# A change to a kernel

A Trainium2 kernel in raw Bass. Each change is traced through the code before it is run; then its result is given, and at the end why.

## The inputs

The reference program's inputs, by name, type and shape:

~~~text
x: float32 [32, 512, 64, 64]
L0_conv_conv1_w: float32 [128, 512]
L0_conv_bn1_g: float32 [128]
L0_conv_bn1_b: float32 [128]
L0_conv_bn1_m: float32 [128]
L0_conv_bn1_v: float32 [128]
L0_conv_q_w: float32 [64, 128]
L0_conv_bnq_g: float32 [64]
L0_conv_bnq_b: float32 [64]
L0_conv_bnq_m: float32 [64]
L0_conv_bnq_v: float32 [64]
L0_conv_k_w: float32 [16, 128]
L0_conv_v_w: float32 [32, 128]
L0_conv_bnv_g: float32 [32]
L0_conv_bnv_b: float32 [32]
L0_conv_bnv_m: float32 [32]
L0_conv_bnv_v: float32 [32]
L0_conv_emb: float32 [16, 15, 15]
L0_conv_bn2_g: float32 [128]
L0_conv_bn2_b: float32 [128]
L0_conv_bn2_m: float32 [128]
L0_conv_bn2_v: float32 [128]
L0_conv_conv3_w: float32 [512, 128]
L0_conv_bn3_g: float32 [512]
L0_conv_bn3_b: float32 [512]
L0_conv_bn3_m: float32 [512]
L0_conv_bn3_v: float32 [512]
~~~

## The kernel

This version passes the check below. Parts that the changes do not touch are left out, as marked.

~~~python
from contextlib import ExitStack
import concourse.bass as bass
from concourse import mybir
F32 = mybir.dt.float32
BF16 = mybir.dt.bfloat16
ALU = mybir.AluOpType
ACT = mybir.ActivationFunctionType
AX_X = mybir.AxisListType.X
P = 128
EPS = 1e-5
GROUPS = 32
R = 15
PAD = (R - 1) // 2
BY, BX = 8, 8
PIX = BY * BX
WY, WX = BY + R - 1, BX + R - 1
WIN = WY * WX
NT = 4
LASTW = WIN - (NT - 1) * P
NPART = 3
SPLIT = [(0, 0), (1, 0), (2, 0), (0, 1), (1, 1), (0, 2)]
CHUNK = 1024
STAT_STEPS = [4, 5, 6, 7, 9, 10, 11, 12]
GN_AFTER = {13: "gmean", 14: "gvar", 15: "bias1"}
ROWS = 2
PARTS = BY // ROWS
POOL_TILES = [1, 2, 4, 6, 8, 10, 12, 13]
EXP_AFTER = 3
SUM_AFTER = 1
VECTOR_PART = 1
WGEN_AT = [0, 3, 6, 9]
def front_order():
    return ["c0", "c1", "q0", "k0", "c2", "q1", "k1", "c3", "q2", "k2", "q3", "k3"]
def lambda_order(with_stats):
    order = []
    for i in range(16):
        if i < 15:
            order += [f"w{i + 1}.{part}" for part in range(PARTS)]
        if with_stats and i in GN_AFTER:
            order.append(GN_AFTER[i])
    return order
LEAD = [f"w0.{part}" for part in range(PARTS)] + ["cl"]
LEAD_AT = {12: 1, 13: 1, 14: 1, 15: 2}
def output_order(with_lead):
    order, lead = [], list(LEAD)
    for n in range(16):
        order.append(f"o{n // 4}.{n % 4}")
        for _ in range(LEAD_AT.get(n, 0) if with_lead else 0):
            order.append(lead.pop(0))
    return order
def lambda_block(nc, x, w1, bn1, wq, bnq, wk, wv, bnv, emb, bn2, w3, bn3, out):
    B, C, H, W = x.shape
    N = H * W
    CT = C // P
    MID = w1.shape[0]
    QC = wq.shape[0]
    DK = wk.shape[0]
    DV = wv.shape[0]
    HEADS = QC // DK
    KV = DV + DK
    NCH = N // CHUNK
    HALF = 512
    NBY, NXB = H // BY, W // BX
    XQ = 2
    NQ = NXB // XQ
    NBLK = NBY * XQ
    UNITS = NQ * NT
    assert MID == P and HEADS * DV == P and DV == 32 and NCH == 4 and CT == 4 and NQ == 4
    XM = (H + 2 * PAD + BY - 1) // BY
    WPAD = W + 2 * PAD
    PT = N // P
    CPG = C // GROUPS
    KC = LASTW + DK
    ECOLS = WX + BX
    EOFF = BX * WY
# ... lines 76 to 78 left out
    with ctx:
        def sb(name, shape, dt=F32):
            return ctx.enter_context(nc.sbuf_tensor(name, shape, dt))
        def sem(name):
            return ctx.enter_context(nc.semaphore(name))
        X = sb("X", [P, NCH, CT, CHUNK])
        region = sb("region", [P, 2 * NBLK * HEADS * PIX])
        Q = sb("Q", [len(SPLIT) * DK, HEADS, N], BF16)
        h2 = sb("h2", [P, N])
        V = sb("V", [P, NT, NXB, NBY * DV])
        vX = sb("vX", [W, BY, XM, DV])
        vD = nc.dram_tensor("v_windows", (WPAD, WY, NBY * DV), F32, kind="Internal").ap()
        vS = sb("vS", [P, PT, DV])
        kS = sb("kS", [P, PT, DK])
        T = sb("T", [P, CHUNK])
        w1T = sb("w1T", [P, CT, MID])
        w1e = sb("w1e", [P, CT, MID])
        w3T = sb("w3T", [P, CT, P])
        wqT = sb("wqT", [P, QC])
        wkvT = sb("wkvT", [P, KV])
        grp = sb("grp", [P, P])
        ident = sb("ident", [P, P])
        qD = nc.dram_tensor("q_parts", (QC, NPART, N), BF16, kind="Internal").ap()
# ... lines 102 to 107 left out
        psc = sb("psc", [P, 8])
        pbi = sb("pbi", [P, 8])
# ... lines 110 to 124 left out
        Wt = region[:, :].rearrange("p (u b n) -> p u b n", u=2, n=HEADS * PIX)
        h1 = region[:, 0:2 * CHUNK].rearrange("p (u n) -> p u n", u=2)
        q0 = region[0:QC, 2 * CHUNK:2 * CHUNK + N // 2].bitcast(BF16)
        q12 = region[QC:2 * QC, 2 * CHUNK:2 * CHUNK + N].bitcast(BF16).rearrange("p (a n) -> p a n", a=2)
        r1 = region[QC:2 * QC, 2 * CHUNK + N:4 * CHUNK + N].rearrange("p (u n) -> p u n", u=2)
        Qv = Q[:, :, :].rearrange("p h (yb yo xb xo) -> p h xb yb yo xo", yo=BY, xb=NXB, xo=BX)
        h2v = h2[:, :].rearrange("p (y x) -> p y x", x=W)
        Vv = V[:, :, :, :].rearrange("p t xb (yb v) -> p t xb yb v", v=DV)
        o = 0
        w1r = region[:, o:o + C]; o += C
        w3r = region[:, o:o + CT * P].rearrange("p (t n) -> p t n", t=CT); o += CT * P
        wqr = region[0:QC, o:o + MID]; o += MID
        wkvr = region[0:KV, o:o + MID]; o += MID
        vbb = region[0:DV, o:o + P]; o += P
        NE = len(SPLIT) * DK
        RR = R * R
# ... lines 141 to 146 left out
        ring = [ctx.enter_context(nc.psum_tensor(f"ring{i}", [P, CHUNK], F32)) for i in range(3)]
        acc = [ctx.enter_context(nc.psum_tensor(f"acc{i}", [P, HALF], F32)) for i in range(2)]
# ... lines 149 to 186 left out
        setup_zero = sem("setup_zero")
        half_relu = sem("half_relu")
        pool_out = sem("pool_out")
        w_by_act = sem("w_by_act")
        w_by_dve = sem("w_by_dve")
        half_done = sem("half_done")
        h2_ready = sem("h2_ready")
        out_ready = sem("out_ready")
        dve_link = sem("dve_link")
        HEAD = 1
        N_VOUT = -(-WY // BY)
        VEC_TILES = [n for n in range(NCH * CT) if n not in POOL_TILES]
        W_ACT = (PARTS - 1) * UNITS + 1
        NPOOL, NVEC = len(POOL_TILES), len(VEC_TILES)
        GN_USES = ["gmean", "gvar", "bias1"]
        FRONT = front_order()
        LAM = lambda_order(True)
        LAM_END = lambda_order(False)
        OUT = output_order(True)
        OUT_END = output_order(False)
        FIRST = len(GN_USES + FRONT + LEAD)
        PER = len(LAM) + len(FRONT) + len(OUT)
        assert PER % 3 == 0
        class Uses:
            def __init__(self, order, start, it):
                self.order, self.it = order, it
                self.at = {name: n for n, (name, _b) in enumerate(order)}
                self.start = start
            def slot(self, name):
                return (self.start + self.at[name]) % 3
            def full(self, name):
                return self.it * (PER // 3) + (self.start + self.at[name]) // 3 + 1
            def before(self, name):
                n = self.at[name] - 3
                return self.order[n] if n >= 0 else None
# ... lines 222 to 242 left out
        def images(order, b):
            return [(name, b) for name in order]
        def uses_before_loop():
            return Uses(images(GN_USES + FRONT + LEAD, 0), 0, 0)
        def uses_in_loop(b):
            order = [(name, b + 1 if name in GN_USES else b) for name in LAM] + images(FRONT, b + 1)
            return Uses(order + [(name, b + 1 if name in LEAD else b) for name in OUT], FIRST, b)
        def uses_after_loop():
            return Uses(images(LAM_END + OUT_END, B - 1), FIRST, B - 1)
        block = ctx.enter_context(nc.Block())
        @block.sync
        def _(sp):
            def load_x(b, j):
                sp.dma_start(X[:, j, :, :], xv[b, :, :, j * CHUNK:(j + 1) * CHUNK]).then_inc(x_in[j], 16)
            def store_q(b, j):
                sp.wait_ge(qparts_ready, b * NCH + j + 1)
                cols = slice(j * CHUNK, (j + 1) * CHUNK)
                sp.dma_start(qD[:, 0, cols], q0[:, cols]).then_inc(q_out, 16)
                sp.dma_start(qD[:, 1:NPART, cols], q12[:, :, cols]).then_inc(q_out, 16)
            def spread(b):
                sp.wait_ge(vx_ready, b * BY + BY)
                for a in range(0, WY, BY):
                    n = min(BY, WY - a)
# ... lines 266 to 273 left out
                row = NBY * DV
                for t in range(NT):
                    n = P if t < NT - 1 else LASTW
                    p0 = 0 if t < NT - 1 else DK
                    src = bass.AP(vD.tensor, t * P * row, [[row, n], [BX * WY * row, NXB], [1, row]])
                    sp.dma_start(V[p0:p0 + n, t, :, :], src).then_inc(v_in, 16)
            def during_lambda(b, last):
                if not last:
                    for j in range(NCH):
                        sp.wait_ge(out_done[j], b * (16 * CT) + HEAD)
                        load_x(b + 1, j)
            def during_output(b):
                for j in range(NCH):
                    for t in range(CT):
                        n = j * CT + t
                        if n in POOL_TILES:
                            sp.wait_ge(pool_out, b * NPOOL + HEAD + POOL_TILES.index(n) + 1)
                        else:
                            sp.wait_ge(out_ready, b * NVEC + VEC_TILES.index(n) + 1)
                        sp.dma_start(ov[b, :, t, j * CHUNK:(j + 1) * CHUNK],
                                     X[:, j, t, :]).then_inc(out_done[j], 16)
            def reload(b, j):
                sp.dma_start(X[:, j, :, :], xv[b, :, :, j * CHUNK:(j + 1) * CHUNK]).then_inc(res_in[j], 16)
            for j in range(NCH):
                sp.sem_inc(out_done[j], HEAD)
# ... lines 299 to 301 left out
            sp.dma_start(wqr, wq).then_inc(setup_in, 16)
            sp.dma_start(wkvr[0:DV, :], wv).then_inc(setup_in, 16)
            sp.dma_start(wkvr[DV:KV, :], wk).then_inc(setup_in, 16)
            for g in range(len(SPLIT)):
                sp.dma_start(emb6[g * DK:(g + 1) * DK, :], emb.rearrange("k a b -> k (a b)")).then_inc(setup_in, 16)
# ... lines 307 to 319 left out
            for x0 in (0, PAD + W):
                for a in range(0, WY, BY):
                    n = min(BY, WY - a)
                    sp.dma_start(vD[x0:x0 + PAD, a:a + n, :],
                                 vX[0:PAD, 0:n, 0:NBY, :].rearrange("x r m v -> x r (m v)")).then_inc(setup_vd, 16)
            sp.wait_ge(setup_vd, 2 * N_VOUT * 16)
            for j in range(NCH):
# ... lines 327 to 342 left out
            for j in range(NCH):
                sp.wait_ge(out_done[j], e * (16 * CT) + HEAD)
                reload(e, j)
            during_output(e)
            for j in range(NCH):
                sp.wait_ge(out_done[j], B * 16 * CT + HEAD)
        N_SETUP_IN = 16 * (5 + len(SPLIT) + 16 + 4 * CT)
        @block.tensor
        def _(pe):
            def take(u, name):
                s = u.slot(name)
                prior = u.before(name)
                if prior:
                    pe.wait_ge(*moved(*prior))
                return ring[s], ring_full[s]
            def gn_product(u, b, name):
                if name == "gmean":
                    pe.wait_ge(stats_ready, b * 2 + 1)
                    dst, full = take(u, name)
                    nc.tensor.matmul(dst[:, 0:CT], grp[:, :], mv[:, :, 0], start=True, stop=True).then_inc(full, 1)
                elif name == "gvar":
                    pe.wait_ge(stats_ready, b * 2 + 2)
                    dst, full = take(u, name)
                    nc.tensor.matmul(dst[:, 0:CT], grp[:, :], gve[:, :], start=True, stop=True).then_inc(full, 1)
                else:
                    pe.wait_ge(w1e_ready, b + 1)
                    dst, full = take(u, name)
                    for c in range(CT):
                        last = nc.tensor.matmul(dst[:, 0:1], w1e[:, c, :], gmean[:, c:c + 1],
                                                start=(c == 0), stop=(c == CT - 1))
                    last.then_inc(full, 1)
            def front(u, b):
                for name in FRONT:
                    kind, j = name[0], int(name[1])
                    if kind == "c":
                        if j == 0:
                            for i in range(NCH):
                                pe.wait_ge(x_in[i], b * 16 + 16)
                        dst, full = take(u, name)
                        for hh in range(CHUNK // HALF):
                            for c in range(CT):
                                last = nc.tensor.matmul(dst[:, hh * HALF:(hh + 1) * HALF], w1e[:, c, :],
                                                        X[:, j, c, hh * HALF:(hh + 1) * HALF],
                                                        start=(c == 0), stop=(c == CT - 1))
                        last.then_inc(full, 1)
                    elif kind == "q":
                        pe.wait_ge(h1_ready, b * NCH + j + 1)
                        dst, full = take(u, name)
                        for hh in range(CHUNK // HALF):
                            last = nc.tensor.matmul(dst[0:QC, hh * HALF:(hh + 1) * HALF], wqT[:, :],
                                                    h1[:, j % 2, hh * HALF:(hh + 1) * HALF], start=True, stop=True)
                        last.then_inc(full, 1)
                    else:
                        dst, full = take(u, name)
                        for i in range(CHUNK // P):
                            last = nc.tensor.matmul(dst[:, i * KV:(i + 1) * KV], h1[:, j % 2, i * P:(i + 1) * P],
                                                    wkvT[:, :], start=True, stop=True)
                        last.then_inc(full, 1)
            def weights(u, i, part):
                q, t = divmod(i, NT)
                dst, full = take(u, f"w{i}.{part}")
                n = HEADS * NBLK
                for k in range(ROWS * BX):
                    yo, xo = part * ROWS + k // BX, k % BX
                    if t < NT - 1:
                        e0 = EOFF + t * P - xo * WY - yo
                        lhsT = Epad[:, e0:e0 + P]
                    else:
                        lhsT = Elast[:, yo * BX + xo, :]
                    last = nc.tensor.matmul(dst[:, k * n:(k + 1) * n], lhsT,
                                            Qv[:, :, XQ * q:XQ * (q + 1), :, yo, xo],
                                            start=(k * n % HALF == 0), stop=True, skip_group_check=True)
                last.then_inc(full, 1)
            def lead(u, b, name):
                if name == "cl":
                    pe.wait_ge(soft_ready, b * NCH + NCH)
                    dst, full = take(u, name)
                    for i in range(PT):
                        last = nc.tensor.matmul(dst[0:DK, 0:DV], kS[:, i, :], vS[:, i, :],
                                                start=(i == 0), stop=(i == PT - 1))
                    last.then_inc(full, 1)
                else:
                    if name == LEAD[0]:
                        pe.wait_ge(q_in, b * (16 * len(SPLIT)) + 16 * len(SPLIT))
                    weights(u, 0, LEAD.index(name))
            def lam(u, b, with_stats):
                pe.wait_ge(whole_sum, b * NVEC + HEAD)
                pe.wait_ge(cl_ready, b + 1)
                pe.wait_ge(v_in, b * (16 * NT) + 16 * NT)
                for i in range(UNITS):
                    q, t = divmod(i, NT)
                    k = P if t < NT - 1 else KC
                    pe.wait_ge(w_by_act, b * W_ACT + (PARTS - 1) * (i + 1) + 1)
                    if i:
                        pe.wait_ge(w_by_dve, b * (UNITS - 1) + i)
                    if i == NT - 1:
                        pe.wait_ge(content_ready, b + 1)
                    for blk in range(NBLK):
                        if i < UNITS - 1 and blk in WGEN_AT:
                            weights(u, i + 1, WGEN_AT.index(blk))
                        xbi, yb = divmod(blk, NBY)
                        if t == 0 and yb == 0:
                            pe.wait_ge(h2_ready, b * NXB + HEAD + max(XQ * (q - 1) + xbi + 1, 0))
                        for h in range(HEADS):
                            last = nc.tensor.matmul(acc[xbi][h * DV:(h + 1) * DV, yb * PIX:(yb + 1) * PIX],
                                                    Vv[0:k, t, XQ * q + xbi, yb, :],
                                                    Wt[0:k, (i + 1) % 2, blk, h * PIX:(h + 1) * PIX],
                                                    start=(t == 0 and yb == 0), stop=(t == NT - 1),
                                                    skip_group_check=True)
                        if yb == NBY - 1:
                            last.then_inc(half_done, 1)
                    if with_stats and i in GN_AFTER:
                        gn_product(u, b + 1, GN_AFTER[i])
            def output(u, b, order):
                pe.wait_ge(h2_ready, b * NXB + HEAD + NXB)
                for name in order:
                    if name in LEAD:
                        lead(u, b + 1, name)
                        continue
                    j, t = (int(a) for a in name[1:].split("."))
                    dst, full = take(u, name)
                    for hh in range(CHUNK // HALF):
                        n0 = j * CHUNK + hh * HALF
                        last = nc.tensor.matmul(dst[:, hh * HALF:(hh + 1) * HALF], w3T[:, t, :],
                                                h2[:, n0:n0 + HALF], start=True, stop=True)
                    last.then_inc(full, 1)
            pe.wait_ge(setup_scaled, 1)
            pe.wait_ge(setup_pool, 3)
            for c in range(CT):
                nc.tensor.matmul(ring[0][:, c * P:(c + 1) * P], w1r[:, c * P:(c + 1) * P], ident[:, :],
                                 start=True, stop=True)
# ... lines 474 to 477 left out
            nc.tensor.matmul(ring[1][:, QC:QC + KV], wkvr, ident[0:KV, 0:KV], start=True, stop=True)
            nc.tensor.matmul(ring[1][:, P:P + DV], vbb, ident[0:DV, 0:DV], start=True, stop=True).then_inc(setup_pe, 1)
            u = uses_before_loop()
            for name in GN_USES:
# ... lines 482 to 492 left out
            output(u, B - 1, OUT_END)
        def move_weights(engine_copy, u, i, part):
            m = P if i % NT < NT - 1 else KC
            n = ROWS * BX
            src = ring[u.slot(f"w{i}.{part}")][0:m, :].rearrange("m (k h b) -> m h b k", k=n, h=HEADS)
            dst = Wt[0:m, (i + 1) % 2, :, :].rearrange("m b (h y k) -> m h b y k", h=HEADS, k=n)[:, :, :, part, :]
            return engine_copy(dst, src)
        @block.scalar
        def _(act):
            def full(u, name):
                act.wait_ge(ring_full[u.slot(name)], u.full(name))
                return ring[u.slot(name)]
            def sqrt_of_var(b):
                act.wait_ge(gvar_ready, b + 1)
                nc.scalar.activation(gsq[:, :], gvar[:, :], ACT.Sqrt).then_inc(sqrt_done, 1)
            def front(u, b):
                for name in FRONT:
                    kind, j = name[0], int(name[1])
                    if kind == "c":
                        if j == 0:
                            act.wait_ge(nb1_ready, b + 1)
                        if j >= 2:
                            act.wait_ge(ring_full[u.slot(f"k{j - 2}")], u.full(f"k{j - 2}"))
                        src = full(u, name)
                        nc.scalar.activation(h1[:, j % 2, :], src[:, :], ACT.Relu, bias=nb1[:, 0:1])\
                            .then_inc(h1_ready, 1)
                    elif kind == "q":
                        src = full(u, name)
                        nc.scalar.activation(q0[:, j * CHUNK:(j + 1) * CHUNK], src[0:QC, :], ACT.Identity,
                                             bias=pbi[0:QC, 2:3]).then_inc(qh_ready, 1)
                    else:
                        act.wait_ge(r1_ready, b * NCH + j + 1)
                        nc.scalar.copy(q12[:, 0, j * CHUNK:(j + 1) * CHUNK], r1[:, j % 2, :]).then_inc(qm_done, 1)
                        if j:
                            softmax_exp(b, j - 1)
                act.wait_ge(vs_ready, b * NCH + NCH)
                for r in range(BY):
                    m0 = 0 if r >= PAD else 1
                    y0 = m0 * BY + r - PAD
                    odd = y0 % 2
                    nc.scalar.copy(vX[:, r, m0:m0 + NBY, :],
                                   vS[W * odd:W * (odd + 1), y0 // 2:PT:BY // 2, :]).then_inc(vx_ready, 1)
                    if r == EXP_AFTER:
                        softmax_exp(b, NCH - 1)
            def softmax_exp(b, j):
                cols = slice(j * (CHUNK // P), (j + 1) * (CHUNK // P))
                act.wait_ge(kmax_done, b * NCH + j + 1)
                nc.scalar.activation(kS[:, cols, :], kS[:, cols, :], ACT.Exp).then_inc(kexp_done, 1)
            def lead(u, name):
                src = full(u, name)
                if name == "cl":
                    nc.scalar.copy(clS[:, :], src[0:DK, 0:DV]).then_inc(cl_ready, 1)
                else:
                    move_weights(nc.scalar.copy, u, 0, LEAD.index(name)).then_inc(w_by_act, 1)
            def lam(u, b, with_stats):
                act.wait_ge(pool_out, b * NPOOL + HEAD)
                def move(i):
                    for part in range(PARTS):
                        if part != VECTOR_PART:
                            full(u, f"w{i}.{part}")
                            move_weights(nc.scalar.copy, u, i, part).then_inc(w_by_act, 1)
                for i in range(UNITS):
                    if i < UNITS - 1:
                        move(i + 1)
                    q, t = divmod(i, NT)
                    if t == NT - 1:
                        for xbi in range(XQ):
                            act.wait_ge(half_done, b * (XQ * UNITS) + XQ * i + xbi + 1)
                            x0 = (q * XQ + xbi) * BX
                            nc.scalar.activation(h2v[:, :, x0:x0 + BX],
                                                 acc[xbi][:, :].rearrange("p (y x) -> p y x", x=BX), ACT.Relu,
                                                 bias=pbi[:, 1:2], scale=psc[:, 1:2]).then_inc(h2_ready, 1)
                    if with_stats and GN_AFTER.get(i) == "gvar":
                        sqrt_of_var(b + 1)
            def output(u, b, order):
                for name in order:
                    if name in LEAD:
                        lead(u, name)
                        continue
                    j, t = (int(a) for a in name[1:].split("."))
                    if j * CT + t in POOL_TILES:
                        i = POOL_TILES.index(j * CT + t)
                        act.wait_ge(half_sum, b * NPOOL + HEAD + i + 1)
                        nc.scalar.activation(h1[:, i % 2, :], h1[:, i % 2, :], ACT.Relu,
                                             bias=bcur[:, t:t + 1]).then_inc(half_relu, 1)
            act.sem_inc(h2_ready, HEAD)
            act.wait_ge(setup_dve, 1)
            nc.scalar.activation(psc[:, :], par[:, 3, :], ACT.Sqrt).then_inc(setup_act, 1)
            sqrt_of_var(0)
            act.wait_ge(setup_vd, 2 * N_VOUT * 16)
            u = uses_before_loop()
            front(u, 0)
            for name in LEAD:
                lead(u, name)
            with act.Fori(0, B - 1) as b:
                u = uses_in_loop(b)
                lam(u, b, True)
                front(u, b + 1)
                output(u, b, OUT)
            u = uses_after_loop()
            lam(u, B - 1, False)
            output(u, B - 1, OUT_END)
        @block.vector
        def _(dve):
            class Chain:
                def __init__(self, base):
                    self.base, self.n = base, 0
                def __call__(self, ins):
                    self.n += 1
                    ins.then_inc(dve_link, 1)
                    dve.wait_ge(dve_link, self.base + self.n)
            def full(u, name):
                dve.wait_ge(ring_full[u.slot(name)], u.full(name))
                return ring[u.slot(name)]
            def stats_part(b, n):
                j, hh = divmod(n, 2)
                if hh == 0:
                    dve.wait_ge(x_in[j], b * 16 + 16)
                for c in range(CT):
                    last = nc.vector.bn_stats(st[:, c, n, :], X[:, j, c, hh * HALF:(hh + 1) * HALF])
                return last
            def newton(chain, v, r, t):
                chain(nc.vector.tensor_tensor(t, r, r, ALU.mult))
                chain(nc.vector.tensor_tensor(t, t, v, ALU.mult))
                chain(nc.vector.tensor_scalar(t, t, -0.5, 1.5, ALU.mult, ALU.add))
                chain(nc.vector.tensor_tensor(r, r, t, ALU.mult))
            def gn_aggregate(chain, b, last):
                chain(last)
                nc.vector.memset(gtmp[:, :], 0.0)
                for c in range(CT):
                    done = nc.vector.bn_aggr(mv[:, c, :], st[:, c, :, :].rearrange("p a s -> p (a s)"))
                done.then_inc(stats_ready, 1)
            def gn_mean(chain, u, b):
                src = full(u, "gmean")
                nc.vector.tensor_copy(gmean[:, :], src[:, 0:CT]).then_inc(gmean_ready, 1)
                dve.wait_ge(gmean_ready, b + 1)
                chain(nc.vector.tensor_tensor(gtmp[:, :], mv[:, :, 0], gmean[:, :], ALU.subtract))
                chain(nc.vector.tensor_tensor(gtmp[:, :], gtmp[:, :], gtmp[:, :], ALU.mult))
                nc.vector.tensor_tensor(gve[:, :], gtmp[:, :], mv[:, :, 1], ALU.add).then_inc(stats_ready, 1)
            def gn_var(chain, u, b):
                src = full(u, "gvar")
                nc.vector.tensor_scalar(gvar[:, :], src[:, 0:CT], EPS, None, ALU.add).then_inc(gvar_ready, 1)
                dve.wait_ge(sqrt_done, b + 1)
                chain(nc.vector.reciprocal(rstd[:, :], gsq[:, :]))
                newton(chain, gvar[:, :], rstd[:, :], gtmp[:, :])
                for c in range(CT):
                    last = nc.vector.tensor_scalar(w1e[:, c, :], w1T[:, c, :], rstd[:, c:c + 1], None, ALU.mult)
                last.then_inc(w1e_ready, 1)
                chain(nc.vector.tensor_tensor(gtmp[:, :], gmean[:, :], rstd[:, :], ALU.mult))
                chain(nc.vector.tensor_tensor(bnew[:, :], pbi[:, 4:8], gtmp[:, :], ALU.subtract))
            def gn_bias(u, b):
                src = full(u, "bias1")
                nc.vector.tensor_tensor(nb1[:, :], pbi[:, 0:1], src[:, 0:1], ALU.subtract).then_inc(nb1_ready, 1)
            def keep_for_output(chain):
                chain(nc.vector.tensor_copy(rcur[:, :], rstd[:, :]))
                chain(nc.vector.tensor_scalar(r1cur[:, :], rstd[:, :], 1.0, None, ALU.add))
                chain(nc.vector.tensor_copy(bcur[:, :], bnew[:, :]))
            def front(chain, u, b):
                for name in FRONT:
                    kind, j = name[0], int(name[1])
                    if kind == "q":
                        src = full(u, name)
                        dve.wait_ge(qh_ready, b * NCH + j + 1)
                        if j >= 2:
                            dve.wait_ge(qparts_ready, b * NCH + j - 1)
                        nc.vector.scalar_tensor_tensor(r1[:, j % 2, :], src[0:QC, :], pbi[0:QC, 2:3],
                                                       q0[:, j * CHUNK:(j + 1) * CHUNK],
                                                       ALU.add, ALU.subtract).then_inc(r1_ready, 1)
                    elif kind == "k":
                        src = full(u, name)
                        n = CHUNK // P
                        kv = src[:, 0:n * KV].rearrange("p (n c) -> p n c", c=KV)
                        chain(nc.vector.tensor_copy(kS[:, j * n:(j + 1) * n, :], kv[:, :, DV:KV]))
                        nc.vector.tensor_tensor(vS[:, j * n:(j + 1) * n, :], kv[:, :, 0:DV],
                                                vbias[:, :].unsqueeze(1).to_broadcast([P, n, DV]),
                                                ALU.add).then_inc(vs_ready, 1)
                        softmax_max(chain, j)
                        if j:
                            softmax_sum(chain, b, j - 1)
            def k_chunk(j):
                n = CHUNK // P
                k, m = kS[:, j * n:(j + 1) * n, :], kst[:, j * n:(j + 1) * n]
                return k, m, m.unsqueeze(2).to_broadcast([P, n, DK])
            def softmax_max(chain, j):
                k, m, spread = k_chunk(j)
                chain(nc.vector.reduce_max(m, k, AX_X))
                nc.vector.tensor_tensor(k, k, spread, ALU.subtract).then_inc(kmax_done, 1)
            def softmax_sum(chain, b, j):
                k, m, spread = k_chunk(j)
                dve.wait_ge(kexp_done, b * NCH + j + 1)
                chain(nc.vector.reduce_sum(m, k, AX_X))
                chain(nc.vector.reciprocal(m, m))
                nc.vector.tensor_tensor(k, k, spread, ALU.mult).then_inc(soft_ready, 1)
            def lam(chain, u, b, with_stats):
                def move(i):
                    full(u, f"w{i}.{VECTOR_PART}")
                    move_weights(nc.vector.tensor_copy, u, i, VECTOR_PART).then_inc(w_by_dve, 1)
                dve.wait_ge(pool_out, b * NPOOL + HEAD)
                for i in range(UNITS):
                    if i < UNITS - 1:
                        move(i + 1)
                    if with_stats and i in STAT_STEPS:
                        n = STAT_STEPS.index(i)
                        last = stats_part(b + 1, n)
                        if n == len(STAT_STEPS) - 1:
                            gn_aggregate(chain, b + 1, last)
                    if with_stats:
                        if GN_AFTER.get(i) == "gmean":
                            gn_mean(chain, u, b + 1)
                        if GN_AFTER.get(i) == "gvar":
                            gn_var(chain, u, b + 1)
                        if GN_AFTER.get(i) == "bias1":
                            gn_bias(u, b + 1)
            def output(chain, u, b, softmax):
                for n in range(NCH * CT):
                    j, t = divmod(n, CT)
                    if t == 0:
                        dve.wait_ge(res_in[j], b * 16 + 16)
                    src = full(u, f"o{j}.{t}")
                    if n in POOL_TILES:
                        i = POOL_TILES.index(n)
                        if i >= 2:
                            dve.wait_ge(pool_out, b * NPOOL + HEAD + i - 1)
                        nc.vector.scalar_tensor_tensor(h1[:, i % 2, :], X[:, j, t, :], rcur[:, t:t + 1],
                                                       src[:, :], ALU.mult, ALU.add).then_inc(half_sum, 1)
                    else:
                        i = VEC_TILES.index(n)
                        if i:
                            dve.wait_ge(out_ready, b * NVEC + i)
                        nc.vector.scalar_tensor_tensor(T[:, :], X[:, j, t, :], r1cur[:, t:t + 1], src[:, :],
                                                       ALU.mult, ALU.add).then_inc(whole_sum, 1)
                        dve.wait_ge(whole_sum, b * NVEC + HEAD + i + 1)
                        nc.vector.scalar_tensor_tensor(X[:, j, t, :], T[:, :], bcur[:, t:t + 1], X[:, j, t, :],
                                                       ALU.add, ALU.max).then_inc(out_ready, 1)
                    if softmax and n == SUM_AFTER:
                        softmax_sum(chain, b + 1, NCH - 1)
                dve.wait_ge(out_ready, b * NVEC + NVEC)
                dve.wait_ge(half_relu, b * NPOOL + NPOOL)
            dve.sem_inc(whole_sum, HEAD)
            dve.sem_inc(half_sum, HEAD)
            chain = Chain(0)
            nc.vector.memset(vX[:, :, :, :], 0.0).then_inc(setup_zero, 1)
            chain(nc.vector.memset(Epad[:, :], 0.0))
            chain(nc.vector.memset(Elast[:, :, :], 0.0))
            dve.wait_ge(setup_in, N_SETUP_IN)
            g, be, m, v = (par[:, a, :] for a in range(4))
            nc.vector.tensor_scalar(v, v, EPS, None, ALU.add).then_inc(setup_dve, 1)
            dve.wait_ge(setup_act, 1)
            chain(nc.vector.reciprocal(g8[:, 0, :], psc[:, :]))
            newton(chain, v, g8[:, 0, :], g8[:, 1, :])
# ... lines 743 to 749 left out
            chain(nc.vector.tensor_scalar(wkvr[0:DV, :], wkvr[0:DV, :], psc[0:DV, 3:4], None, ALU.mult))
            nc.vector.tensor_copy(vbb, pbi[0:DV, 3:4].to_broadcast([DV, P])).then_inc(setup_scaled, 1)
            chain(nc.vector.tensor_copy(epart[0], emb6))
            chain(nc.vector.tensor_tensor(eres, emb6, epart[0], ALU.subtract))
            nc.vector.tensor_copy(epart[1], eres).then_inc(setup_parts, 1)
            dve.wait_ge(setup_parts, 1)
            nc.vector.tensor_tensor(epart[2], eres, epart[1], ALU.subtract).then_inc(setup_parts, 2)
            dve.wait_ge(setup_pe, 1)
            nc.vector.tensor_copy(w1T[:, :, :].rearrange("p c n -> p (c n)"), ring[0][:, 0:HALF])
            nc.vector.tensor_copy(w3T[:, :, :].rearrange("p c n -> p (c n)"), ring[0][:, HALF:2 * HALF])
            nc.vector.tensor_copy(wqT[:, :], ring[1][:, 0:QC])
            nc.vector.tensor_copy(wkvT[:, :], ring[1][:, QC:QC + KV])
            chain(nc.vector.tensor_copy(vbias[:, :], ring[1][:, P:P + DV]))
            dve.wait_ge(setup_edma, 16 * len(SPLIT))
            chain(nc.vector.tensor_copy(Epad[:, EOFF:EOFF + R * WY].rearrange("p (b a) -> p b a", a=WY)[:, :, 0:R],
                                        Esel.rearrange("p (a b) -> p b a", a=R)))
            dve.wait_ge(setup_pool, 4)
            for yo in range(BY):
                for xo in range(BX):
# ... lines 769 to 773 left out
                last = stats_part(0, n)
            gn_aggregate(chain, 0, last)
            gn_mean(chain, u, 0)
            gn_var(chain, u, 0)
            gn_bias(u, 0)
            keep_for_output(chain)
            front(chain, u, 0)
            softmax_sum(chain, 0, NCH - 1)
            pre = chain.n
            LOOP_LINKS = 29
            with dve.Fori(0, B - 1) as b:
                chain = Chain(b * LOOP_LINKS + pre)
                u = uses_in_loop(b)
                lam(chain, u, b, True)
                front(chain, u, b + 1)
                output(chain, u, b, True)
                keep_for_output(chain)
                assert chain.n == LOOP_LINKS, chain.n
            chain = Chain((B - 1) * LOOP_LINKS + pre)
            u = uses_after_loop()
            lam(chain, u, B - 1, False)
            output(chain, u, B - 1, False)
        @block.gpsimd
        def _(pool):
            nc.gpsimd.memset(par[:, :, :], 1.0).then_inc(setup_pool, 1)
            nc.gpsimd.memset(ident[:, :], 0.0).then_inc(setup_pool, 1)
            pool.wait_ge(setup_pool, 2)
            nc.gpsimd.affine_select(out=ident[:, :], in_=ident[:, :], compare_op=ALU.not_equal, fill=1.0, base=0,
                                    pattern=[[-1, P]], channel_multiplier=1).then_inc(setup_pool, 1)
            nc.gpsimd.memset(dlt, 0.0).then_inc(setup_gp, 1)
            n = 1
            for g in range(NPART):
                pool.wait_ge(setup_gp, n)
                nc.gpsimd.affine_select(out=dlt, in_=dlt, compare_op=ALU.not_equal, fill=1.0, base=-g * DK,
                                        pattern=[[-1, DK]], channel_multiplier=1).then_inc(setup_gp, 1)
                n += 1
            nc.gpsimd.memset(grp[:, :], 1.0 / CPG).then_inc(setup_gp, 1)
            nc.gpsimd.memset(zeros[:, :], 0.0).then_inc(setup_gp, 1)
            n += 2
            gv = grp[:, :].rearrange("p (a c) -> p a c", c=CPG)
            pool.wait_ge(setup_gp, n)
            nc.gpsimd.affine_select(out=gv, in_=gv, compare_op=ALU.is_ge, fill=0.0, base=0,
                                    pattern=[[-CPG, P // CPG], [0, CPG]], channel_multiplier=1).then_inc(setup_gp, 1)
            n += 1
            pool.wait_ge(setup_gp, n)
            nc.gpsimd.affine_select(out=gv, in_=gv, compare_op=ALU.is_ge, fill=0.0, base=CPG - 1,
                                    pattern=[[CPG, P // CPG], [0, CPG]], channel_multiplier=-1).then_inc(setup_pool, 1)
            def split_q(b, outputs, after_content):
                pool.wait_ge(pool_out, outputs * NPOOL + HEAD)
                if after_content:
                    pool.wait_ge(content_ready, b)
                for j in range(NCH):
                    cols = slice(j * CHUNK, (j + 1) * CHUNK)
                    pool.wait_ge(qm_done, b * NCH + j + 1)
                    nc.gpsimd.tensor_tensor(q12[:, 1, cols], r1[:, j % 2, :], q12[:, 0, cols], ALU.subtract)\
                        .then_inc(qparts_ready, 1)
            def output(b, splits):
                pool.wait_ge(qparts_ready, splits * NCH)
                for i, n in enumerate(POOL_TILES):
                    j, t = divmod(n, CT)
                    pool.wait_ge(half_relu, b * NPOOL + i + 1)
                    nc.gpsimd.tensor_tensor(X[:, j, t, :], X[:, j, t, :], h1[:, i % 2, :], ALU.add)\
                        .then_inc(pool_out, 1)
            def content(b):
                pool.wait_ge(cl_ready, b + 1)
                spread, none = (a[:, :].unsqueeze(1).to_broadcast([DK, NXB * NBY, DV]) for a in (clS, zeros))
                nc.gpsimd.tensor_tensor(V[0:DK, NT - 1, :, :].rearrange("k xb (yb v) -> k (xb yb) v", v=DV),
                                        spread, none, ALU.add).then_inc(content_ready, 1)
            pool.sem_inc(pool_out, HEAD)
            split_q(0, 0, False)
            pool.wait_ge(qparts_ready, NCH)
            content(0)
            with pool.Fori(0, B - 1) as b:
                split_q(b + 1, b, True)
                output(b, b + 2)
                pool.wait_ge(pool_out, b * NPOOL + NPOOL + HEAD)
                content(b + 1)
            output(B - 1, B)
_IN = ["x"] + ["L0_conv_" + n for n in (
    "conv1_w bn1_g bn1_b bn1_m bn1_v q_w bnq_g bnq_b bnq_m bnq_v k_w v_w bnv_g bnv_b bnv_m bnv_v emb "
    "bn2_g bn2_b bn2_m bn2_v conv3_w bn3_g bn3_b bn3_m bn3_v").split()]
def kernel(**inputs):
# ... lines 856 to 860 left out
    for name in _IN:
        a = np.ascontiguousarray(inputs[name])
        arrays[name + "_dram"] = a
        ap[name.replace("L0_conv_", "")] = nc.dram_tensor(name + "_dram", a.shape, mybir.dt.from_np(a.dtype),
                                                          kind="ExternalInput").ap()
    out = nc.dram_tensor("out_dram", inputs["x"].shape, F32, kind="ExternalOutput").ap()
# ... lines 867 to 872 left out
~~~

## The check

Each version is built for the chip and then run in the instruction-level simulator with its race detector on. The run must end, and the outputs must be finite and agree with the reference within bounds. A version can fail by a data race, a semaphore race, a deadlock, NaN or inf, wrong values, a read of memory that it has not written, or a refusal by the build. The simulator fills memory that was never written with NaN and refuses most reads of bytes that still belong to an earlier tile. The race detector takes semaphore waits and drains, with what follows from them, as order. Queue order serves between TensorE's matmuls and transposes, except in the row-tile case below; on another engine it does not order a compute instruction's write after an earlier compute instruction's read, whatever the distance. It also counts as data races, when nothing orders them, two engines on one PSUM bank and 32-partition quadrant, reads included; two matmuls from different row tiles of one tiling mode into one bank and quadrant; and two Pool instructions in which different Q7 cores both read or both write the same 16 partitions, the cores being counted from each operand's start partition. A wait on an engine's compute instruction covers its earlier compute instructions. Most reads of SBUF or PSUM bytes last written under another tensor's name are refused, padding included.

## Change 1, to the kernel above

~~~diff
--- before.py
+++ after.py
@@ -28,7 +28,7 @@
 EXP_AFTER = 3
 SUM_AFTER = 1
 VECTOR_PART = 1
-WGEN_AT = [0, 3, 6, 9]
+WGEN_AT = [0, 1, 1, 1]
 def front_order():
     return ["c0", "c1", "q0", "k0", "c2", "q1", "k1", "c3", "q2", "k2", "q3", "k3"]
 def lambda_order(with_stats):
@@ -65,6 +65,9 @@
     NQ = NXB // XQ
     NBLK = NBY * XQ
     UNITS = NQ * NT
+    COLS = 4
+    GROUPED = NBLK // COLS
+    assert COLS * DV == P and GROUPED * HEADS * PIX == 2 * HALF
     assert MID == P and HEADS * DV == P and DV == 32 and NCH == 4 and CT == 4 and NQ == 4
     XM = (H + 2 * PAD + BY - 1) // BY
     WPAD = W + 2 * PAD
@@ -85,12 +88,12 @@
         region = sb("region", [P, 2 * NBLK * HEADS * PIX])
         Q = sb("Q", [len(SPLIT) * DK, HEADS, N], BF16)
         h2 = sb("h2", [P, N])
+        sums = sb("sums", [P, 2, HEADS, GROUPED, PIX])
+        hD = nc.dram_tensor("lambda_sums", (NQ, COLS, DV, HEADS, GROUPED * PIX), F32, kind="Internal").ap()
         V = sb("V", [P, NT, NXB, NBY * DV])
         vX = sb("vX", [W, BY, XM, DV])
         vD = nc.dram_tensor("v_windows", (WPAD, WY, NBY * DV), F32, kind="Internal").ap()
-        vS = sb("vS", [P, PT, DV])
         kS = sb("kS", [P, PT, DK])
-        T = sb("T", [P, CHUNK])
         w1T = sb("w1T", [P, CT, MID])
         w1e = sb("w1e", [P, CT, MID])
         w3T = sb("w3T", [P, CT, P])
@@ -128,7 +131,10 @@
         q12 = region[QC:2 * QC, 2 * CHUNK:2 * CHUNK + N].bitcast(BF16).rearrange("p (a n) -> p a n", a=2)
         r1 = region[QC:2 * QC, 2 * CHUNK + N:4 * CHUNK + N].rearrange("p (u n) -> p u n", u=2)
         Qv = Q[:, :, :].rearrange("p h (yb yo xb xo) -> p h xb yb yo xo", yo=BY, xb=NXB, xo=BX)
-        h2v = h2[:, :].rearrange("p (y x) -> p y x", x=W)
+        T = sums[:, 0, :, :, :].rearrange("p h i n -> p (h i n)")
+        vS = sums[:, 1, :, :, :].rearrange("p h i n -> p (h i n)").rearrange("p (n c) -> p n c", c=DV)
+        h2v = h2[:, :].rearrange("p (xb yb yo xo) -> p yb yo xb xo", xb=NXB, yb=NBY, yo=BY)
+        h2g = h2[:, :].rearrange("p (q c n) -> p q c n", q=NQ, c=COLS)
         Vv = V[:, :, :, :].rearrange("p t xb (yb v) -> p t xb yb v", v=DV)
         o = 0
         w1r = region[:, o:o + C]; o += C
@@ -190,6 +196,9 @@
         w_by_act = sem("w_by_act")
         w_by_dve = sem("w_by_dve")
         half_done = sem("half_done")
+        sums_out = [sem(f"sums_out{i}") for i in range(2)]
+        h_stored = [sem(f"h_stored{i}") for i in range(2)]
+        h_in = sem("h_in")
         h2_ready = sem("h2_ready")
         out_ready = sem("out_ready")
         dve_link = sem("dve_link")
@@ -277,11 +286,24 @@
                     p0 = 0 if t < NT - 1 else DK
                     src = bass.AP(vD.tensor, t * P * row, [[row, n], [BX * WY * row, NXB], [1, row]])
                     sp.dma_start(V[p0:p0 + n, t, :, :], src).then_inc(v_in, 16)
+            def read_sums(b, q):
+                sp.wait_ge(h_stored[q % 2], b * (8 * NQ) + 16 * (q // 2 + 1))
+                for h in range(HEADS):
+                    sp.dma_start(h2g[h * DV:(h + 1) * DV, q, :, :],
+                                 hD[q, :, :, h, :].rearrange("c v n -> v c n")).then_inc(h_in, 16)
             def during_lambda(b, last):
                 if not last:
                     for j in range(NCH):
                         sp.wait_ge(out_done[j], b * (16 * CT) + HEAD)
                         load_x(b + 1, j)
+                for q in range(NQ):
+                    for i in range(2):
+                        sp.wait_ge(sums_out[i], b * NQ + HEAD + q + 1)
+                    sp.dma_start(hD[q].rearrange("c v h n -> (c v) (h n)"),
+                                 sums[:, q % 2, :, :, :].rearrange("p h i n -> p (h i n)")).then_inc(h_stored[q % 2], 16)
+                    if q:
+                        read_sums(b, q - 1)
+                read_sums(b, NQ - 1)
             def during_output(b):
                 for j in range(NCH):
                     for t in range(CT):
@@ -437,24 +459,28 @@
                         pe.wait_ge(w_by_dve, b * (UNITS - 1) + i)
                     if i == NT - 1:
                         pe.wait_ge(content_ready, b + 1)
-                    for blk in range(NBLK):
-                        if i < UNITS - 1 and blk in WGEN_AT:
-                            weights(u, i + 1, WGEN_AT.index(blk))
-                        xbi, yb = divmod(blk, NBY)
-                        if t == 0 and yb == 0:
-                            pe.wait_ge(h2_ready, b * NXB + HEAD + max(XQ * (q - 1) + xbi + 1, 0))
-                        for h in range(HEADS):
-                            last = nc.tensor.matmul(acc[xbi][h * DV:(h + 1) * DV, yb * PIX:(yb + 1) * PIX],
+                    for g in range(GROUPED):
+                        if i < UNITS - 1:
+                            for part in range(PARTS):
+                                if WGEN_AT[part] == g:
+                                    weights(u, i + 1, part)
+                        bank, half = divmod(g, 2)
+                        if t == 0 and half == 0:
+                            pe.wait_ge(sums_out[bank], b * NQ + HEAD + q)
+                        for c in range(COLS):
+                            xbi, yb = divmod(c * GROUPED + g, NBY)
+                            last = nc.tensor.matmul(acc[bank][c * DV:(c + 1) * DV, half * HEADS * PIX:
+                                                              (half + 1) * HEADS * PIX],
                                                     Vv[0:k, t, XQ * q + xbi, yb, :],
-                                                    Wt[0:k, (i + 1) % 2, blk, h * PIX:(h + 1) * PIX],
-                                                    start=(t == 0 and yb == 0), stop=(t == NT - 1),
+                                                    Wt[0:k, (i + 1) % 2, c * GROUPED + g, :],
+                                                    start=(t == 0 and half == 0), stop=(t == NT - 1),
                                                     skip_group_check=True)
-                        if yb == NBY - 1:
+                        if half == 1:
                             last.then_inc(half_done, 1)
                     if with_stats and i in GN_AFTER:
                         gn_product(u, b + 1, GN_AFTER[i])
             def output(u, b, order):
-                pe.wait_ge(h2_ready, b * NXB + HEAD + NXB)
+                pe.wait_ge(h2_ready, b * NCH + NCH)
                 for name in order:
                     if name in LEAD:
                         lead(u, b + 1, name)
@@ -462,9 +488,9 @@
                     j, t = (int(a) for a in name[1:].split("."))
                     dst, full = take(u, name)
                     for hh in range(CHUNK // HALF):
-                        n0 = j * CHUNK + hh * HALF
+                        yb = (j * CHUNK + hh * HALF) // (BY * W)
                         last = nc.tensor.matmul(dst[:, hh * HALF:(hh + 1) * HALF], w3T[:, t, :],
-                                                h2[:, n0:n0 + HALF], start=True, stop=True)
+                                                h2v[:, yb, :, :, :], start=True, stop=True)
                     last.then_inc(full, 1)
             pe.wait_ge(setup_scaled, 1)
             pe.wait_ge(setup_pool, 3)
@@ -497,6 +523,9 @@
             src = ring[u.slot(f"w{i}.{part}")][0:m, :].rearrange("m (k h b) -> m h b k", k=n, h=HEADS)
             dst = Wt[0:m, (i + 1) % 2, :, :].rearrange("m b (h y k) -> m h b y k", h=HEADS, k=n)[:, :, :, part, :]
             return engine_copy(dst, src)
+        def move_sums(engine_copy, q, bank):
+            src = acc[bank][:, :].rearrange("p (i h n) -> p h i n", i=2, h=HEADS)
+            return engine_copy(sums[:, q % 2, :, 2 * bank:2 * bank + 2, :], src)
         @block.scalar
         def _(act):
             def full(u, name):
@@ -505,7 +534,12 @@
             def sqrt_of_var(b):
                 act.wait_ge(gvar_ready, b + 1)
                 nc.scalar.activation(gsq[:, :], gvar[:, :], ACT.Sqrt).then_inc(sqrt_done, 1)
-            def front(u, b):
+            def bn2_relu(b, j):
+                if j == 0:
+                    act.wait_ge(h_in, b * (16 * HEADS * NQ) + 16 * HEADS * NQ)
+                part = h2[:, j * CHUNK:(j + 1) * CHUNK]
+                nc.scalar.activation(part, part, ACT.Relu, bias=pbi[:, 1:2], scale=psc[:, 1:2]).then_inc(h2_ready, 1)
+            def front(u, b, with_h2):
                 for name in FRONT:
                     kind, j = name[0], int(name[1])
                     if kind == "c":
@@ -525,6 +559,8 @@
                         nc.scalar.copy(q12[:, 0, j * CHUNK:(j + 1) * CHUNK], r1[:, j % 2, :]).then_inc(qm_done, 1)
                         if j:
                             softmax_exp(b, j - 1)
+                        if with_h2:
+                            bn2_relu(b - 1, j)
                 act.wait_ge(vs_ready, b * NCH + NCH)
                 for r in range(BY):
                     m0 = 0 if r >= PAD else 1
@@ -556,12 +592,10 @@
                         move(i + 1)
                     q, t = divmod(i, NT)
                     if t == NT - 1:
-                        for xbi in range(XQ):
-                            act.wait_ge(half_done, b * (XQ * UNITS) + XQ * i + xbi + 1)
-                            x0 = (q * XQ + xbi) * BX
-                            nc.scalar.activation(h2v[:, :, x0:x0 + BX],
-                                                 acc[xbi][:, :].rearrange("p (y x) -> p y x", x=BX), ACT.Relu,
-                                                 bias=pbi[:, 1:2], scale=psc[:, 1:2]).then_inc(h2_ready, 1)
+                        act.wait_ge(half_done, b * (2 * UNITS) + 2 * i + 1)
+                        if q >= 2:
+                            act.wait_ge(h_stored[q % 2], b * (8 * NQ) + 16 * (q // 2))
+                        move_sums(nc.scalar.copy, q, 0).then_inc(sums_out[0], 1)
                     if with_stats and GN_AFTER.get(i) == "gvar":
                         sqrt_of_var(b + 1)
             def output(u, b, order):
@@ -575,22 +609,24 @@
                         act.wait_ge(half_sum, b * NPOOL + HEAD + i + 1)
                         nc.scalar.activation(h1[:, i % 2, :], h1[:, i % 2, :], ACT.Relu,
                                              bias=bcur[:, t:t + 1]).then_inc(half_relu, 1)
-            act.sem_inc(h2_ready, HEAD)
+            act.sem_inc(sums_out[0], HEAD)
             act.wait_ge(setup_dve, 1)
             nc.scalar.activation(psc[:, :], par[:, 3, :], ACT.Sqrt).then_inc(setup_act, 1)
             sqrt_of_var(0)
             act.wait_ge(setup_vd, 2 * N_VOUT * 16)
             u = uses_before_loop()
-            front(u, 0)
+            front(u, 0, False)
             for name in LEAD:
                 lead(u, name)
             with act.Fori(0, B - 1) as b:
                 u = uses_in_loop(b)
                 lam(u, b, True)
-                front(u, b + 1)
+                front(u, b + 1, True)
                 output(u, b, OUT)
             u = uses_after_loop()
             lam(u, B - 1, False)
+            for j in range(NCH):
+                bn2_relu(B - 1, j)
             output(u, B - 1, OUT_END)
         @block.vector
         def _(dve):
@@ -647,7 +683,7 @@
                 chain(nc.vector.tensor_copy(rcur[:, :], rstd[:, :]))
                 chain(nc.vector.tensor_scalar(r1cur[:, :], rstd[:, :], 1.0, None, ALU.add))
                 chain(nc.vector.tensor_copy(bcur[:, :], bnew[:, :]))
-            def front(chain, u, b):
+            def front(chain, u, b, with_h2):
                 for name in FRONT:
                     kind, j = name[0], int(name[1])
                     if kind == "q":
@@ -660,6 +696,8 @@
                                                        ALU.add, ALU.subtract).then_inc(r1_ready, 1)
                     elif kind == "k":
                         src = full(u, name)
+                        if j == 0 and with_h2:
+                            dve.wait_ge(h_stored[1], b * (8 * NQ))
                         n = CHUNK // P
                         kv = src[:, 0:n * KV].rearrange("p (n c) -> p n c", c=KV)
                         chain(nc.vector.tensor_copy(kS[:, j * n:(j + 1) * n, :], kv[:, :, DV:KV]))
@@ -691,6 +729,12 @@
                 for i in range(UNITS):
                     if i < UNITS - 1:
                         move(i + 1)
+                    q, t = divmod(i, NT)
+                    if t == NT - 1:
+                        dve.wait_ge(half_done, b * (2 * UNITS) + 2 * i + 2)
+                        if q >= 2:
+                            dve.wait_ge(h_stored[q % 2], b * (8 * NQ) + 16 * (q // 2))
+                        move_sums(nc.vector.tensor_copy, q, 1).then_inc(sums_out[1], 1)
                     if with_stats and i in STAT_STEPS:
                         n = STAT_STEPS.index(i)
                         last = stats_part(b + 1, n)
@@ -730,6 +774,7 @@
                 dve.wait_ge(half_relu, b * NPOOL + NPOOL)
             dve.sem_inc(whole_sum, HEAD)
             dve.sem_inc(half_sum, HEAD)
+            dve.sem_inc(sums_out[1], HEAD)
             chain = Chain(0)
             nc.vector.memset(vX[:, :, :, :], 0.0).then_inc(setup_zero, 1)
             chain(nc.vector.memset(Epad[:, :], 0.0))
@@ -777,7 +822,7 @@
             gn_var(chain, u, 0)
             gn_bias(u, 0)
             keep_for_output(chain)
-            front(chain, u, 0)
+            front(chain, u, 0, False)
             softmax_sum(chain, 0, NCH - 1)
             pre = chain.n
             LOOP_LINKS = 29
@@ -785,7 +830,7 @@
                 chain = Chain(b * LOOP_LINKS + pre)
                 u = uses_in_loop(b)
                 lam(chain, u, b, True)
-                front(chain, u, b + 1)
+                front(chain, u, b + 1, True)
                 output(chain, u, b, True)
                 keep_for_output(chain)
                 assert chain.n == LOOP_LINKS, chain.n
~~~

### Trace

**Step 1. Hunks.**
- `WGEN_AT = [0, 1, 1, 1]`: weight parts are now placed by group index.
- `COLS`, `GROUPED` and an assert.
- New `sums`, `hD`; `vS` and `T` stop being tensors.
- `T`, `vS` become views of `sums`; `h2v` is reordered, `h2g` is new.
- Semaphores `sums_out[2]`, `h_stored[2]`, `h_in`.
- SP: `read_sums`, and stores in `during_lambda`.
- PE `lam`: groups over `acc[bank]`; PE `output`: new `h2_ready` count and `h2v` operand.
- `move_sums`: bank 0 by ACT, bank 1 by DVE.
- ACT: `bn2_relu` in `front` and after the loop; HEAD moves to `sums_out[0]`.
- DVE: `h_stored[1]` wait at k0, `move_sums`, HEAD on `sums_out[1]`.

**Step 2. Shapes.** `NCH == 4` gives N = 4096. The choices H = W = 64, NBY = NXB = 8 fit `NQ == 4`, with NBLK = 16, HEADS = 4, GROUPED = 4. The assert gives 4·4·64 = 1024 = 2·HALF. `sums` takes 2·1024·4 = 8192 bytes per partition; `T` and `vS` gave back 4096 each. Net growth is zero.

**Step 3. Does the index algebra survive?** PE writes block `c*4+g` to partitions 32c.., columns half·256 + h·64 + n, in bank g//2. `move_sums` reads `(i h n)` as h,i,n into `sums[:, q%2, :, 2*bank:2*bank+2, :]`, so i = g. `hD[q]` is c,v,h,(i n). `read_sums` puts it at partition 32h+v, column q·1024 + c·256 + i·64 + n. For q=1, c=2, i=3: block 11, xbi=1, yb=3, xb=3; column 1024+512+192 = 1728 = 3·512+3·64, which is what `(xb yb yo xo)` says. In `Wt`, the pixel is part·16+k with yo = 2·part + k//8, so yo·8+xo. `h2v[:, yb]` streams yo,xb,xo, 512 columns in image order. Each DMA pair matches: [128,1024] and [32,4,256]. The mapping holds.

**Step 4. Are the operands legal?** The acc matmul has K = 128 or KC (100+16 = 116 with DK = 16), M = 32 and 256 columns, inside one 2 KiB bank. The `h2v` operand has three free dims, as does the existing `Qv[:, :, ...]` operand. The copies out of PSUM are fp32, on ACT and DVE. The DMAs touch SBUF and DRAM only. Legal.

**Step 5. Accumulation bits.** `start=(t == 0 and half == 0)`: g=0 clears bank 0 in quadrant c, then g=1 without start finds clear bits and overwrites. The Trainium skill's PSUM page gives this as the idiom for groups with disjoint columns, first flag only on the first matmul. Each c is its own quadrant, so c=1 does not clear c=0. Later t accumulates on both halves.

**Step 6. Can PE and a reader meet on an acc bank?** `half_done` rises twice a unit. At unit 3 of b=0, ACT waits for 7 (g=1) and DVE for 8 (g=3). PE then writes bank 1 while ACT reads bank 0: different banks. For q=1 PE waits `sums_out[bank]` ≥ 0+1+1 = 2, HEAD plus one move. For b=1, q=0: 4+1 = 5, four moves. A bank is never rewritten before its move.

**Step 7. Do the ring and weights stall?** At unit i, w(i+1).0 comes at g=0 and the other parts at g=1. Part 3 needs w(i+1).0 moved; ACT's `move(i+1)` precedes its `half_done` wait for unit i. DVE likewise moves part 1 before its wait. From unit 3 to 4: ACT needs only count 7 from finished matmuls before it goes on to `move(5)`. The use order equals LAM, parts 0 to 3. `Wt[i%2]` is overwritten after `ring_full` from a matmul behind unit i-1. At unit 15 no weights are made; bias1 needs `w1e_ready` from step 14, which does not depend on the q=3 move. No cycle.

**Step 8. Can `sums` be overwritten during its store?** At q=2 ACT and DVE wait `h_stored[0]` ≥ 32b+16, the q=0 store; at q=3 `h_stored[1]` ≥ 32b+16. Could two stores share a count in flight? SP issues store 0, store 1, then `read_sums(0)` waits 16 on semaphore 0 before store 2; `read_sums(1)` precedes store 3. One store per semaphore is in flight, so the DMA page's warning on shared semaphores is met.

**Step 9. T over slot 0.** Its first write in output follows `full(o0.0)`, from PE behind `h2_ready`, from ACT behind `h_in`, from SP behind the q=2 store. The reverse: at q=0 of the next image ACT writes slot 0 after T's last read. DVE closes output with `dve.wait_ge(out_ready, b * NVEC + NVEC)`, then raises `w_by_dve`; PE waits on that at i ≥ 1, and ACT on `half_done` at i=3. Ordered.

**Step 10. vS over slot 1.** Before k0, DVE waits `h_stored[1]` ≥ 32(b+1): both odd stores. `vS` readers are ACT's vX copies and PE's cl. At q=1 ACT and DVE are behind `half_done`, and PE is behind `v_in`, hence behind `spread`'s `vx_ready` wait; cl is earlier on PE. `spread` is partly left out, but its wait is printed. Writes and reads carry one name, `sums`. Front(0) runs before any sums are moved, so its missing wait loses nothing.

**Step 11. h2 and hD.** `h_in` counts 16·4·4 = 256 an image, and `bn2_relu` waits for all 256(b+1). Its four increments match PE's `b * NCH + NCH`; HEAD is rightly gone from both. The next image's reads into h2 follow PE's previous output through `half_done`, a move and `sums_out`. hD[q] is rewritten only after ACT's `h_in` wait, through the same `sums_out`. `front(u, b + 1, True)` passes b+1-1 = b. Every h2 byte is loaded: 4 heads × 32 partitions, 4 q × 1024 columns.

**Step 12. Is there a wait cycle at front?** ACT at k0 needs `read_sums(3)`, which needs both q=3 moves and the q=2 and q=3 stores. SP does these after `load_x`, before leaving `during_lambda`. Lines 327 to 342, which call it, are left out; its `last` parameter is already there. The final `bn2_relu` calls precede ACT's output, which PE waits on. DVE's chain count gains no link, so 29 stands. `moved` is left out too, and the ring names it serves are unchanged.

**Step 13. Weighing.** No fault was found. The riskiest access is `vS` writing over sums slot 1 while the q=3 store may read it; `dve.wait_ge(h_stored[1], b * (8 * NQ))` closes it. Doubt remains only in the unprinted SP order. The forecast is a pass.

Verdict before the run: it passes the check (chance of passing: 88 in 100).

### Result

The version passed the check.

## Why change 1 passed

A near version failed with a data race:

~~~text
RaceCondition: Single-core race (core 0)
WRITE(sums) without proper synchronization with prior op READ(sums) that updates h_stored0 to 16, but this WRITE only waited on h_stored0 >= 0. The prior op is SDMA packets on HWDGE queue of SP (qSPDynamicHW) engines 0,1,2,3,4,5,6,7,8,9,10,11,12,13,14,15 (#84 on engine 0).
Prior Instruction I-188 :  SP DMACopy wait:S[sums_out1]>=R[SP_tmp_184] out=[dt.float32@lambda_sums_set:[[1024, 128], [1, 1024]]] in=[dt.float32@sums_set:[[2048, 128], [1, 1024]]] queue=qSPDynamicHW mode=Copy oob_is_err=True cce_op=AluOpType.bypass single_packet=False ant_dge_precooked=True  update:S[h_stored0]+=16
[cut]
~~~

From that version to this one:

~~~diff
--- before.py
+++ after.py
@@ -594,4 +594,6 @@
                     if t == NT - 1:
                         act.wait_ge(half_done, b * (2 * UNITS) + 2 * i + 1)
+                        if q >= 2:
+                            act.wait_ge(h_stored[q % 2], b * (8 * NQ) + 16 * (q // 2))
                         move_sums(nc.scalar.copy, q, 0).then_inc(sums_out[0], 1)
                     if with_stats and GN_AFTER.get(i) == "gvar":
@@ -731,4 +733,6 @@
                     if t == NT - 1:
                         dve.wait_ge(half_done, b * (2 * UNITS) + 2 * i + 2)
+                        if q >= 2:
+                            dve.wait_ge(h_stored[q % 2], b * (8 * NQ) + 16 * (q // 2))
                         move_sums(nc.vector.tensor_copy, q, 1).then_inc(sums_out[1], 1)
                     if with_stats and i in STAT_STEPS:
~~~

The easiest place to break is the two-slot `sums` buffer. ACT writes bank 0's half and DVE bank 1's half into `sums[:, q % 2, ...]`, and SP's DMA reads the slot out to `hD[q]`. At q=2 slot 0 is written again. `half_done` shows only that PE has finished; `sums_out` runs from the copies to SP and PE. Neither shows that the q=0 store has read the slot.

The line that does is `h_stored[q % 2], b * (8 * NQ) + 16 * (q // 2)`, on both engines: 32b+16 on semaphore 0 at q=2, 32b+16 on semaphore 1 at q=3. `read_sums(0)` precedes store 2 and `read_sums(1)` store 3, so the count cannot come from a later store.

The near version lacks just these waits. Its message names the SP copy I-188, which reads `sums` and raises `h_stored0` to 16, against a `sums` write that waited only for 0. The message as printed does not name the writer; it is likely the q=2 copy by ACT or DVE.

The rule comes from the DMA skill page, and the message agrees: of the counts on a DMA's semaphore, only the full completion count orders work after it. The kernel before the change had no `sums`; ACT wrote `h2` straight from `acc`. The near version on a chip: not run.

The trace in hindsight. The deciding step is 8: it gives the two waits the near version lacks, with the right values, and shows one store per semaphore in flight. Step 13 ranks `vS` over slot 1 as the riskiest access; that line also matters, but the failure shown is on slot 0.

Step 13 is false in "Doubt remains only in the unprinted SP order": step 12 itself leaves `moved` out, which is not SP code. Step 4's "DK = 16" is no guess: `DK = wk.shape[0]` and `L0_conv_k_w` is printed as [16, 128]. Steps 10 and 12 lean on the partly unprinted `spread` and the left-out calls of `during_lambda`. The pass settles these doubts for the tested shapes in the simulator.

To carry over. When results gain a staging buffer of two slots that a DMA empties, check that something orders every engine writing a slot again after the DMA that last read it, such as a wait, its own or through a chain of other engines' waits, for that DMA's full completion count, and that no later DMA can fill that count.
